# A change to a kernel

A Trainium2 kernel in raw Bass. Each change is traced through the code before it is run; then its result is given, and at the end why.

## The inputs

From the reference program:

~~~python
kernel_name = 'mk_gnn_resnorm_d1_gnn_r8_304728'
_drawn_inputs = setup_inputs
def setup_inputs(seed: int=0):
    np.random.seed(seed)
    _w = jnp.asarray
    def _rec_inputs():
        import jax
        import jax.numpy as jnp
        _gk = jax.random.key(seed)
        x = -0.000202 + 1 * jax.random.normal(jax.random.fold_in(_gk, 1), (12500, 64), jnp.float32)
        src = jax.random.randint(jax.random.fold_in(_gk, 2), (400000,), 0, 12500, jnp.int32)
        dst = jax.random.randint(jax.random.fold_in(_gk, 3), (400000,), 0, 12500, jnp.int32)
        _o = jnp.argsort(dst, stable=True)
        src = src[_o]
        dst = dst[_o]
        edge_attr_16 = 0.000196303 + 1.00016 * jax.random.normal(jax.random.fold_in(_gk, 11), (400000, 16), jnp.float32)
        return (x, src, dst, edge_attr_16)
    x, src, dst, edge_attr_16 = _rec_inputs()
    def _L0_gnn_setup():
        import jax, jax.numpy as jnp
        import numpy as np
        N_NODES = 12500
        N_EDGES = 200000
        HIDDEN = 64
        EDGE_DIM = 16
        key = jax.random.key(seed)
        ks = jax.random.split(key, 9)
        x = jax.random.normal(ks[0], (N_NODES, HIDDEN), dtype=jnp.float32)
        edge_index = jax.random.randint(ks[1], (2, N_EDGES), 0, N_NODES, dtype=jnp.int32)
        edge_attr = jax.random.normal(ks[2], (N_EDGES, EDGE_DIM), dtype=jnp.float32)
        s1 = 1.0 / np.sqrt(HIDDEN * 2 + EDGE_DIM)
        s2 = 1.0 / np.sqrt(HIDDEN)
        s3 = 1.0 / np.sqrt(HIDDEN * 2)
        W1 = jax.random.uniform(ks[3], (HIDDEN * 2 + EDGE_DIM, HIDDEN), jnp.float32, -s1, s1)
        b1 = jax.random.uniform(ks[4], (HIDDEN,), jnp.float32, -s1, s1)
        W2 = jax.random.uniform(ks[5], (HIDDEN, HIDDEN), jnp.float32, -s2, s2)
        b2 = jax.random.uniform(ks[6], (HIDDEN,), jnp.float32, -s2, s2)
        W3 = jax.random.uniform(ks[7], (HIDDEN * 2, HIDDEN), jnp.float32, -s3, s3)
        b3 = jax.random.uniform(ks[8], (HIDDEN,), jnp.float32, -s3, s3)
        return {'x': x, 'edge_index': edge_index, 'edge_attr': edge_attr, 'W1': W1, 'b1': b1, 'W2': W2, 'b2': b2, 'W3': W3, 'b3': b3}
    _L0_gnn_all = _L0_gnn_setup()
    _L0_gnn_in = {k: v for k, v in _L0_gnn_all.items() if k in ('W1', 'b1', 'W2', 'b2', 'W3', 'b3')}
    del _L0_gnn_all
    return {'x': x, 'src': src, 'dst': dst, 'edge_attr_16': edge_attr_16, 'L0_gnn_W1': _L0_gnn_in['W1'], 'L0_gnn_b1': _L0_gnn_in['b1'], 'L0_gnn_W2': _L0_gnn_in['W2'], 'L0_gnn_b2': _L0_gnn_in['b2'], 'L0_gnn_W3': _L0_gnn_in['W3'], 'L0_gnn_b3': _L0_gnn_in['b3']}
def setup_inputs(seed=0):
    import zlib
    import numpy as np
    out = dict(_drawn_inputs(seed))
    spreads = {}
    factors = {}
    for name, (base, spread) in spreads.items():
        noise = np.random.default_rng([zlib.crc32(name.encode()), seed]).standard_normal(out[name].shape)
        drawn = base * np.exp(spread * noise) if base else spread * noise
        out[name] = jnp.asarray(drawn.astype(out[name].dtype))
    for name, factor in factors.items():
        out[name] = (out[name] * factor).astype(out[name].dtype)
    return out
~~~

## The kernel

This version passes the check below. Parts that the changes do not touch are left out, as marked.

~~~python
import concourse.bass as bass
import concourse.mybir as mybir
from contextlib import ExitStack
def gnn_layer(nc, x, src, dst, edge_attr, W1, b1, W2, b2, W3, b3, out):
    F32, I32, F32R = mybir.dt.float32, mybir.dt.int32, mybir.dt.float32r
    ALU, ACT, AX = mybir.AluOpType, mybir.ActivationFunctionType, mybir.AxisListType
    P = 128
    N, H = x.shape
    E, D = edge_attr.shape
    T = 8
    HT = T // 2
    G = P * T
    FULL = E // G
    TT = (E - FULL * G) // P
    assert 0 < TT < T and E == FULL * G + TT * P and 2 * H == P and T * D == P
    NG = FULL + 1
    WIN = P - H - D
    LASTW = N - WIN
    IOTA = slice(WIN, 2 * WIN)
    OH, XS, EA = slice(0, WIN), slice(WIN, WIN + H), slice(WIN + H, P)
    NT = -(-N // P)
    NPAD = NT * P
    N0 = (NT - 1) * P
    NREM = N - N0
    EPS = 1e-5
    C = HT * P
    B = 24
    BODIES = FULL // B
    S = 12
    CH = 8
    RING = 3
    NW = 6
    LEAD = 3
    CHUNKS = FULL // CH
    assert B % S == 0 and B == CH * RING and B % NW == 0 and FULL - CHUNKS * CH < CH - 1 and FULL > BODIES * B
    LT = B * G * N // (E * P)
    LN = LT * P
    PER_GROUP = LN // B
    LOTS = BODIES - 1
    LAST_T = NT - LOTS * LT
    SETTLED = 4
    LOT_READ, LOT_SUM, LOT_ZC, LOT_SILU, LOT_MEAN, LOT_SQ, LOT_STD, LOT_NORM, LOT_STORE = 8, 9, 10, 11, 12, 13, 14, 15, 17
    assert LN % B == 0 and LAST_T == T and LT < T and SETTLED <= LOT_READ
    QF = FULL // P
    QR = FULL - QF * P
    Q = QF + 1
    PER_BODY = 12
    PICKED = T - 1
    PARTS = 2
    HB = C // H
    ROUNDS = 2
    PLACES = ROUNDS * HB
    SETS = -(-NT // PLACES)
    PLACE_MASK = P * (PLACES - 1)
    PIECES = [(r, c) for r in range(ROUNDS) for c in range(SETS) if c * PLACES + r * HB < NT]
    NP = len(PIECES)
    assert P * PLACES * (1 << (SETS - 1).bit_length()) > NPAD and PER_BODY % 2 == 0
    AFTER_SUMS, AFTER_SECOND, AFTER_FIRST = range(3)
    SPOTS = 3 * B
    def spot(piece):
        return piece * SPOTS // (PER_BODY * NP)
    KEY_MASK = sum(P * PLACES << i for i in range((SETS - 1).bit_length())) + P - 1
    BEGUN = [spot(i * NP) for i in range(PER_BODY)]
    HALF = [spot(i * NP + sum(r == 0 for r, _ in PIECES) - 1) for i in range(PER_BODY)]
    ENDED = [spot(i * NP + NP - 1) for i in range(PER_BODY)]
    KEYED = [min(h + 1, e) for h, e in zip(HALF, ENDED)]
    TARGET = [e // 3 + 3 for e in ENDED]
    assert len(set(t % B for t in TARGET)) == PER_BODY and max(TARGET) < B + S
    FIRST_PICK, BODY_OF = min(TARGET), {t % B: i for i, t in enumerate(TARGET)}
    def picked(g):
        i = BODY_OF.get(g % B)
        return i is not None and 0 <= (g - TARGET[i]) // B < BODIES
    def tiles_of(g):
        return TT if g == FULL else T - picked(g)
    def rows_landed(k, v):
        def upto(g):
            return sum(tiles_of(h) for h in range(g % S, g + 1, S))
        if isinstance(k, int):
            return 16 * upto(k * B + v)
        each = upto(2 * B + v) - upto(B + v)
        assert all(upto(q * B + v) == upto(B + v) + (q - 1) * each for q in range(1, BODIES) if q * B + v < FULL)
        return k * (16 * each) + 16 * (upto(B + v) - each)
    ctx = ExitStack()
    with ctx:
        def sb(name, shape, dt=F32):
            return ctx.enter_context(nc.sbuf_tensor(name, shape, dt))
        def pb(name, banks=()):
            return ctx.enter_context(nc.psum_tensor(name, [P, *banks, C], F32))
        def sem(name):
            return ctx.enter_context(nc.semaphore(name))
        node_d = nc.dram_tensor("node_terms", [NPAD, 2 * H], F32, kind="Internal").ap()
        sums = sb("sums", [P, NPAD])
        parts = sb("parts", [P, PARTS, NT, H], F32R)
        edge_in = sb("edge_in", [P, S, T, P])
        src_i = sb("src_i", [P, RING, CH, T], I32)
        dst_i = sb("dst_i", [P, RING, CH, T], I32)
        ea = sb("ea", [P, RING, CH, T * D])
        dst_g = sums[:, 0:Q * G].bitcast(I32).rearrange("p (q e) -> p q e", e=G)
        xs = sums[:, Q * G:Q * G + NT * H].rearrange("p (k f) -> p k f", f=H)
        at_first, at_last = (sums[:, Q * G + NT * H + i * G:Q * G + NT * H + (i + 1) * G] for i in range(2))
        assert (Q + 2) * G + NT * H <= NPAD
        ident = sb("ident", [P, P])
        iota = sb("iota", [P, P])
        ones = sb("ones", [P, P])
        zero_col = sb("zero_col", [P, 1])
        w_in = sb("w_in", [P, NW, H])
        w_dst = sb("w_dst", [P, H])
        w_node = sb("w_node", [P, 2, 2, H])
        b_node = sb("b_node", [P, 2, H])
        w2_bd = sb("w2_bd", [P, P])
        w3a = sb("w3a", [P, H])
        b1_col = sb("b1_col", [P, 1])
        b2_rep = sb("b2_rep", [P, H])
        base_bc = sb("base_bc", [P, Q * P])
        base_i = sb("base_i", [1, Q * P], I32)
        no_node = sb("no_node", [P, T], I32)
        hi = sb("hi", [P, Q])
        lo = sb("lo", [P, Q])
        base_g = sb("base_g", [P, Q])
        base_diag = sb("base_diag", [P, Q, P])
        early = sb("early", [P, Q])
        outside = sb("outside", [P, 2])
        outside_all = sb("outside_all", [2, 1])
        flags_i = sb("flags_i", [2, 1], I32)
        tail_dst = sb("tail_dst", [P, TT], I32)
        tail_ends = sb("tail_ends", [P, 2, TT])
        ends = sb("ends", [P, Q + 1])
        ends_all = sb("ends_all", [P, 1])
        key_of = sb("key_of", [P, SETS])
        place_of = sb("place_of", [P, PLACES])
        find_i = sb("find_i", [P, 2], I32)
        find = sb("find", [P, 2])
        key_diag = sb("key_diag", [P, P])
        hot_place = [sb("hot_place0", [P, 2, HB]), sb("hot_place1", [P, 2, HB], I32)]
        kept = sb("kept", [P, HB, H])
        rows_T = sb("rows_T", [P, 2, SETS, P], F32R)
        dst_rel = sb("dst_rel", [P, 2, T])
        in_T = sb("in_T", [P, 2, C])
        h_T = sb("h_T", [P, C])
        msg = sb("msg", [P, HT, 2, H])
        beyond = sb("beyond", [P, 4, T])
        masked = sb("masked", [P, C])
        every = sb("every", [P, H])
        pair = sb("pair", [P, 2, 2, H])
        lot_T = sb("lot_T", [P, LN])
        y = sb("y", [P, T, H])
        term = sb("term", [P, T, H])
        total = sb("total", [P, T])
        var = sb("var", [P, T])
        rstd = sb("rstd", [P, T])
        tables = sb("tables", [P, 1])
        done_mark = sb("done_mark", [1, 1])
        in_ps = pb("in_ps", (2,))
        z1_ps = pb("z1_ps")
        z2_ps = pb("z2_ps")
        agg_ps = pb("agg_ps")
        pick_ps = [pb("pick_ps0"), pb("pick_ps1")]
        upd_ps = pb("upd_ps")
        s_zeroed = sem("zeroed")
        s_ident = sem("ident_made")
        s_const = sem("iotas_made")
        s_dst_g = sem("dst_g_loaded")
        s_x = sem("x_loaded")
        s_w = sem("weights_loaded")
        s_chk = sem("check_step")
        s_base = sem("base_spread")
        s_out_T = sem("outside_transposed")
        s_flag = sem("general_known")
        s_split = sem("split_step")
        s_xT = sem("x_transposed")
        s_xTc = sem("x_T_copied")
        s_node = sem("node_terms_done")
        s_nodec = sem("node_terms_copied")
        s_noded = [sem("node_terms_stored0"), sem("node_terms_stored1")]
        s_clear = sem("sums_cleared")
        s_src = [sem(f"src_loaded{q}") for q in range(RING)]
        s_dst = [sem(f"dst_loaded{q}") for q in range(RING)]
        s_ea = [sem(f"ea_loaded{q}") for q in range(RING)]
        s_tail = sem("tail_src_loaded")
        s_tail_dst = sem("tail_dst_loaded")
        s_tail_ea = sem("tail_ea_loaded")
        s_win = [sem(f"window_loaded{w}") for w in range(NW)]
        s_xg = [sem(f"x_gathered{s}") for s in range(S)]
        s_eac = sem("ea_placed")
        s_rel = sem("dst_rel_made")
        s_oh = sem("onehot_made")
        s_in_T = sem("edge_in_transposed")
        s_in_c = sem("edge_in_copied")
        s_z1 = sem("z1_done")
        s_h = sem("h_done")
        s_z2 = sem("z2_done")
        s_biased = sem("z2_biased")
        s_msg = sem("messages_done")
        s_cut = sem("tail_cut")
        s_every = sem("tiles_summed")
        s_masked = sem("messages_masked")
        s_other = sem("second_node_summed")
        s_pair = sem("pair_made")
        s_agg = sem("window_summed")
        s_added = sem("window_added")
        s_find = sem("find_step")
        s_diag = sem("key_diag_made")
        s_keys = sem("keys_spread")
        s_rowsT = sem("rows_T_made")
        s_round = sem("round_done")
        s_picked = sem("rows_picked")
        s_row = sem("picked_tile_made")
        a_clear = sem("any_cleared")
        a_load = sem("any_loaded")
        a_gath = [sem("any_x_src_gathered"), sem("any_x_dst_gathered")]
        a_eac = sem("any_ea_placed")
        a_rel = sem("any_dst_rel_made")
        a_T = sem("any_edge_in_transposed")
        a_Tc = sem("any_edge_in_copied")
        a_z1 = sem("any_z1_done")
# ... lines 216 to 223 left out
            def __init__(self, of):
                self.term, self.x = sem(f"{of}_term_loaded"), sem(f"{of}_x_loaded")
                self.read, self.summed, self.z3 = sem(f"{of}_read"), sem(f"{of}_summed"), sem(f"{of}_z3_done")
                self.upd, self.res, self.tot = sem(f"{of}_update_done"), sem(f"{of}_residual_added"), sem(f"{of}_features_summed")
                self.cen, self.sq, self.sqr = sem(f"{of}_centred"), sem(f"{of}_squared"), sem(f"{of}_squares_summed")
                self.var, self.std, self.rstd = sem(f"{of}_variance_done"), sem(f"{of}_std_done"), sem(f"{of}_rstd_done")
                self.norm, self.out = sem(f"{of}_normalised"), sem(f"{of}_stored")
# ... lines 231 to 233 left out
        ANY = 2
        SRC, DST = 0, 1
        REST = CHUNKS * CH
# ... lines 237 to 249 left out
        BANKS = [(k, min(k + HT, NT)) for k in range(0, NT, HT)]
# ... lines 251 to 253 left out
        def row(w):
            return w.rearrange("(a n) -> a n", a=1)
        def column(w):
            return w.rearrange("(n a) -> n a", a=1)
        msg_all = msg[:, :, :, :].rearrange("p c a f -> p (c a f)")
        def done(k, v):
            return k * B + (v + 1)
        def ring(v):
            return v // CH % RING, v % CH
        def loaded(k, v):
            return k * 16 + 16 * (v // B + 1)
        @block.sync
        def _(sp):
            def load_chunk(c, q):
                sp.dma_start(src_i[:, q, :, :], src_c[c]).then_inc(s_src[q], 16)
                sp.dma_start(dst_i[:, q, :, :], dst_c[c]).then_inc(s_dst[q], 16)
                sp.dma_start(ea[:, q, :, :], ea_c[c]).then_inc(s_ea[q], 16)
            def load_rest(q):
                many = FULL - REST
                sp.dma_start(src_i[:, q, 0:many, :], src_r).then_inc(s_src[q], 16)
                sp.dma_start(dst_i[:, q, 0:many, :], dst_r).then_inc(s_dst[q], 16)
                sp.dma_start(ea[:, q, 0:many, :], ea_r).then_inc(s_ea[q], 16)
                sp.dma_start(src_i[:, q, many, 0:TT], src_t).then_inc(s_tail, 16)
                sp.dma_start(dst_i[:, q, many, 0:TT], dst_t).then_inc(s_tail_dst, 16)
                sp.dma_start(dst_i[:, q, many, TT:T], no_node[:, TT:T]).then_inc(s_tail_dst, 16)
                sp.dma_start(ea[:, q, many, 0:TT * D], ea_t).then_inc(s_tail_ea, 16)
# ... lines 280 to 305 left out
            def load_window(g, w):
                at = sp.value_load(base_i[0:1, bass.ds(g, 1)], min_val=0, max_val=LASTW)
                sp.dma_start(w_in[OH, w, :], node_d[bass.ds(at, WIN), 0:H]).then_inc(s_win[w], 16)
            def load_lot(n, b):
                sp.wait_ge(lots.out, n * 16 + 16)
                sp.dma_start(y[:, 0:LT, :], x[bass.ds(b * LN, LN), :].rearrange("(k p) f -> p k f", p=P)).then_inc(lots.x, 16)
                sp.dma_start(term[:, 0:LT, :],
                             node_d[bass.ds(b * LN, LN), H:2 * H].rearrange("(k p) f -> p k f", p=P)).then_inc(lots.term, 16)
            def store_lot(n, b):
                sp.wait_ge(lots.norm, n + 1)
                sp.dma_start(out[bass.ds(b * LN, LN), :].rearrange("(k p) f -> p k f", p=P), y[:, 0:LT, :]).then_inc(lots.out, 16)
            def body(k, with_lot=True, last=False):
                for u in range(B):
                    if with_lot and u == 0:
                        load_lot(k - 1, k - 1)
                    sp.wait_ge(s_z1, done(k, u))
                    load_window(k * B + (u + NW), u % NW)
                    if u % CH == CH - 1:
                        if not last:
                            load_chunk(k * RING + (RING + u // CH), u // CH)
                        elif u < CH:
                            load_rest(u // CH)
                    if with_lot and u == LOT_STORE:
                        store_lot(k - 1, k - 1)
            def redo(first):
                with sp.Fori(0, LOTS) as b:
                    load_lot(b + first, b)
                    store_lot(b + first, b)
                sp.wait_ge(lots.out, 16 * (first + LOTS + 1))
# ... lines 335 to 356 left out
                def load_any(g):
                    sp.dma_start(src_i[:, 0, 0, :], src_v[g]).then_inc(a_load, 16)
                    sp.dma_start(dst_i[:, 0, 0, :], dst_v[g]).then_inc(a_load, 16)
                    sp.dma_start(ea[:, 0, 0, :], ea_v[g]).then_inc(a_load, 16)
# ... lines 361 to 380 left out
        def _(pool):
# ... lines 382 to 393 left out
            def gather(indices, to_slot, tiles, arrived):
                for t in range(tiles):
                    pool.indirect_dma_start(
                        out=edge_in[:, to_slot, t, XS], out_offset=None, in_=x[:, :],
                        in_offset=bass.IndirectOffsetOnAxis(ap=indices[:, t:t + 1], axis=0),
                    ).then_inc(arrived, 16)
            def fill(k, v, tiles):
                q, column_of = ring(v)
                if column_of == 0:
                    pool.wait_ge(s_src[q], loaded(k, v))
                    pool.nop(nofuse=True)
                gather(src_i[:, q, column_of, :], v % S, tiles, s_xg[v % S])
# ... lines 406 to 410 left out
                def refill(k, v, tiles):
                    pool.wait_ge(s_in_T, done(k, v - S))
                    pool.nop(nofuse=True)
                    fill(k, v, tiles)
# ... lines 415 to 424 left out
                def gather_both(tiles):
                    gather(src_i[:, 0, 0, :], SRC, tiles, a_gath[SRC])
                    gather(dst_i[:, 0, 0, :], DST, tiles, a_gath[DST])
# ... lines 428 to 434 left out
        def _(act):
            act.wait_ge(s_zeroed, 2)
            loads = [(w_in[XS, w, :], W1[0:H, :]) for w in range(NW)]
            loads += [(w_in[EA, w, :], W1[2 * H:2 * H + D, :]) for w in range(NW)]
            loads += [(w_dst[XS, :], W1[H:2 * H, :])]
            for a in range(2):
                half = slice(a * H, a * H + H)
# ... lines 442 to 455 left out
            def place_ea(k, v, tail=False):
                q, column_of = ring(v)
                act.wait_ge(s_ea[q], loaded(k, v))
                if tail:
                    act.wait_ge(s_tail_ea, 16)
                nc.scalar.copy(edge_in[:, v % S, :, EA],
                               ea[:, q, column_of, :].rearrange("p (t d) -> p t d", d=D)).then_inc(s_eac, 1)
            def copy_inputs(k, v):
                act.wait_ge(s_in_T, done(k, v))
                nc.scalar.copy(in_T[:, :, :], in_ps[:, :, :]).then_inc(s_in_c, 1)
            def first_silu(k, v):
                act.wait_ge(s_z1, done(k, v))
                nc.scalar.activation(h_T[:, :], z1_ps[:, :], ACT.Silu, bias=b1_col[:, :]).then_inc(s_h, 1)
            def second_silu(k, v):
                act.wait_ge(s_biased, done(k, v))
                nc.scalar.activation(z2_ps[:, :], z2_ps[:, :], ACT.Silu, bias=zero_col[:, :]).then_inc(s_msg, 1)
# ... lines 472 to 474 left out
            def read_lot(n, b):
                nc.scalar.copy(lot_T[:, :], sums[:, bass.ds(b * LN, LN)]).then_inc(lots.read, 1)
            def update(of, n, m):
                act.wait_ge(of.summed, n + 1)
                nc.scalar.activation(term[:, 0:m, :], term[:, 0:m, :], ACT.Silu, bias=zero_col[:, :]).then_inc(of.upd, 1)
            def deviation(of, n, m):
                act.wait_ge(of.var, n + 1)
                nc.scalar.activation(rstd[:, 0:m], var[:, 0:m], ACT.Sqrt).then_inc(of.std, 1)
                nc.scalar.activation(tables[:, :], zero_col[:, :], ACT.Silu, bias=zero_col[:, :])
            def step(k, u, with_lot=False):
                copy_inputs(k, u + 1)
                if not (isinstance(k, int) and k * B + u + LEAD > FULL):
                    place_ea(k, u + LEAD, tail=isinstance(k, int) and k * B + u + LEAD == FULL)
                second_silu(k, u)
                if with_lot and u == LOT_READ:
                    act.wait_ge(s_added, k * B + SETTLED)
                    read_lot(k - 1, k - 1)
                if with_lot and u == LOT_SILU:
                    update(lots, k - 1, LT)
                if with_lot and u == LOT_STD:
                    deviation(lots, k - 1, LT)
                first_silu(k, u + 1)
            def redo(first):
                with act.Fori(0, LOTS) as b:
                    act.wait_ge(s_sums, 1)
                    read_lot(b + first, b)
                    update(lots, b + first, LT)
                    deviation(lots, b + first, LT)
# ... lines 503 to 517 left out
            with act.Else():
                def any_group(g, loaded_to, tiles):
                    act.wait_ge(a_load, loaded_to)
                    nc.scalar.copy(edge_in[:, SRC, 0:tiles, EA],
                                   ea[:, 0, 0, 0:tiles * D].rearrange("p (t d) -> p t d", d=D)).then_inc(a_eac, 1)
                    act.wait_ge(a_z1, g + 1)
                    nc.scalar.activation(h_T[:, :], z1_ps[:, :], ACT.Silu, bias=b1_col[:, :]).then_inc(a_h, 1)
                    act.wait_ge(a_biased, g + 1)
                    nc.scalar.activation(msg_all, msg_all, ACT.Silu, bias=zero_col[:, :]).then_inc(a_msg, 1)
# ... lines 527 to 534 left out
        def _(dve):
            steps = [0]
            def step_of(ins):
                ins.then_inc(s_chk, 1)
                steps[0] += 1
                dve.wait_ge(s_chk, steps[0])
# ... lines 541 to 564 left out
            nc.vector.tensor_sub(early[:, :], early[:, :], base_g[:, :])
            step_of(nc.vector.scalar_tensor_tensor(out=hi[:, :], in0=hi[:, :], scalar=float(1 - WIN), in1=lo[:, :],
                                                   op0=ALU.add, op1=ALU.max))
            nc.vector.tensor_reduce(outside[:, 0:1], hi[:, :], AX.X, ALU.max)
            step_of(nc.vector.tensor_tensor(early[:, :], early[:, :], hi[:, :], ALU.max))
            def at_ends(dst_of, first, last, n, out_of):
                for to, of in ((first, 0), (last, n - 1)):
                    ins = nc.vector.tensor_tensor(to, dst_of, dst_of[:, :, of:of + 1].to_broadcast(dst_of.shape), ALU.is_equal)
                step_of(ins)
                step_of(nc.vector.tensor_tensor(first, first, last, ALU.max))
                return nc.vector.tensor_reduce(out_of, first, AX.XY, ALU.min)
            for q in range(Q):
                step_of(at_ends(dst_g[:, q, :].rearrange("p (r t) -> p r t", t=T), at_first.rearrange("p (r t) -> p r t", t=T),
                                at_last.rearrange("p (r t) -> p r t", t=T), T, ends[:, q:q + 1]))
            step_of(at_ends(tail_dst[:, :].unsqueeze(1), tail_ends[:, 0:1, :], tail_ends[:, 1:2, :], TT, ends[:, Q:Q + 1]))
            step_of(nc.vector.tensor_reduce(ends_all[:, :], ends[:, :], AX.X, ALU.min))
            step_of(nc.vector.tensor_scalar(ends_all[:, :], ends_all[:, :], -1.0, 1.0, ALU.mult, ALU.add))
            step_of(nc.vector.tensor_tensor(outside[:, 0:1], outside[:, 0:1], ends_all[:, :], ALU.max))
            step_of(nc.vector.tensor_reduce(outside[:, 1:2], early[:, :], AX.X, ALU.max))
            dve.wait_ge(s_out_T, 1)
            step_of(nc.vector.tensor_reduce(outside_all[:, :], z2_ps[0:2, 0:P], AX.X, ALU.max))
            dve.wait_ge(s_base, 1)
            nc.vector.tensor_copy(base_bc[:, :], z1_ps[:, 0:Q * P])
            step_of(nc.vector.tensor_copy(base_i[:, :], z1_ps[0:1, 0:Q * P]))
            nc.vector.tensor_scalar(flags_i[:, :], outside_all[:, :], 0.0, None, ALU.is_gt).then_inc(s_flag, 1)
            dve.wait_ge(s_x, 16 * 2)
            dve.wait_ge(s_w, 16 * n_weights)
            for n, (a, b) in enumerate(BANKS):
                first, second = (parts[:, i, a:b, :] for i in range(PARTS))
                nc.vector.tensor_copy(first, xs[:, a:b, :]).then_inc(s_split, 1)
                dve.wait_ge(s_split, n * 2 + 1)
                nc.vector.tensor_sub(second, xs[:, a:b, :], first).then_inc(s_split, 1)
                dve.wait_ge(s_node, n + 1)
                if n >= 2:
                    dve.wait_ge(s_noded[n % 2], 16 * (n // 2))
                nc.vector.tensor_add(staged[n % 2][:, 0:(b - a) * P].rearrange("p (k c) -> p k c", c=P),
                                     pick_ps[n % 2][:, 0:(b - a) * P].rearrange("p (k c) -> p k c", c=P),
                                     b_node[:, :, :].rearrange("p a f -> p (a f)").unsqueeze(1).to_broadcast([P, b - a, P])
                                     ).then_inc(s_nodec, 1)
            dve.wait_ge(s_split, 2 * len(BANKS))
            nc.vector.memset(sums[:, 0:NPAD // 2], 0.0).then_inc(s_clear, 1)
            def window_start(g):
                return dve.value_load(base_i[0:1, bass.ds(g, 1)], min_val=0, max_val=LASTW)
            def prepare(k, v, tail=False):
                q, column_of = ring(v)
                dve.wait_ge(s_dst[q], loaded(k, v))
                if tail:
                    dve.wait_ge(s_tail_dst, 16 * 2)
                nc.vector.tensor_scalar(dst_rel[:, v % 2, :], dst_i[:, q, column_of, :], base_bc[:, bass.ds(k * B + v, 1)], None,
                                        ALU.subtract).then_inc(s_rel, 1)
                dve.wait_ge(s_rel, done(k, v))
                nc.vector.tensor_scalar(beyond[:, v % 4, :], dst_rel[:, v % 2, :], dst_rel[:, v % 2, 0:1], None, ALU.is_gt)
                nc.vector.tensor_tensor(
                    edge_in[:, v % S, :, OH], agg_ps[:, IOTA].unsqueeze(1).to_broadcast([P, T, WIN]),
                    dst_rel[:, v % 2, :].unsqueeze(2).to_broadcast([P, T, WIN]), ALU.is_equal).then_inc(s_oh, 1)
            def bias_z2():
                return nc.vector.tensor_add(msg[:, :, :, :].rearrange("p c a f -> p (c a) f"),
                                            z2_ps[:, :].rearrange("p (k f) -> p k f", f=H),
                                            b2_rep[:, :].unsqueeze(1).to_broadcast([P, T, H]))
            def add_bias(k, v):
                dve.wait_ge(s_z2, done(k, v))
                z2 = z2_ps[:, :].rearrange("p (k f) -> p k f", f=H)
                nc.vector.tensor_add(z2, z2, b2_rep[:, :].unsqueeze(1).to_broadcast([P, T, H])).then_inc(s_biased, 1)
            def pair_messages(k, v, tail=False):
                dve.wait_ge(s_msg, done(k, v))
                if tail:
                    for tile in range(TT, T):
                        at = tile % HT * P + tile // HT * H
                        ins = nc.vector.memset(z2_ps[:, at:at + H], 0.0)
                    ins.then_inc(s_cut, 1)
                    dve.wait_ge(s_cut, 1)
                nc.vector.tensor_reduce(every[:, :], z2_ps[:, :].rearrange("p (k f) -> p f k", f=H),
                                        AX.X, ALU.add).then_inc(s_every, 1)
                nc.vector.tensor_mul(masked[:, :].rearrange("p (c a f) -> p c a f", a=2, f=H),
                                     z2_ps[:, :].rearrange("p (c a f) -> p c a f", a=2, f=H),
                                     beyond[:, v % 4, :].rearrange("p (a c) -> p c a", a=2).unsqueeze(3).to_broadcast([P, HT, 2, H])
                                     ).then_inc(s_masked, 1)
                dve.wait_ge(s_masked, done(k, v))
                nc.vector.tensor_reduce(pair[:, v % 2, 1, :], masked[:, :].rearrange("p (k f) -> p f k", f=H),
                                        AX.X, ALU.add).then_inc(s_other, 1)
                dve.wait_ge(s_every, done(k, v))
                dve.wait_ge(s_other, done(k, v))
                nc.vector.tensor_sub(pair[:, v % 2, 0, :], every[:, :], pair[:, v % 2, 1, :]).then_inc(s_pair, 1)
            def add_messages(k, v):
                at = window_start(k * B + v)
                dve.wait_ge(s_agg, done(k, v))
                window = sums[:, bass.ds(at, WIN)]
                nc.vector.tensor_add(window, window, agg_ps[:, OH]).then_inc(s_added, 1)
            def find_rows(k, i):
                v = TARGET[i % PER_BODY] + i // PER_BODY * B
                n = k * PER_BODY + i
                q, column_of = ring(v)
                dve.wait_ge(s_src[q], loaded(k, v))
                of = src_i[:, q, column_of, PICKED:PICKED + 1]
                nc.vector.tensor_scalar(find_i[:, 0:1], of, KEY_MASK, None, ALU.bitwise_and).then_inc(s_find, 1)
                nc.vector.tensor_scalar(find_i[:, 1:2], of, PLACE_MASK, None, ALU.bitwise_and).then_inc(s_find, 1)
                dve.wait_ge(s_find, n * 3 + 2)
                nc.vector.tensor_copy(find[:, :], find_i[:, :]).then_inc(s_find, 1)
                dve.wait_ge(s_find, n * 3 + 3)
                nc.vector.tensor_scalar(key_diag[:, :], ident[:, :], find[:, 0:1], None, ALU.mult).then_inc(s_diag, 1)
                for r in range(ROUNDS):
                    nc.vector.tensor_tensor(hot_place[r][:, i % 2, :], place_of[:, r * HB:r * HB + HB],
                                            find[:, 1:2].to_broadcast([P, HB]), ALU.is_equal)
            def make_rows(k, i):
                n = k * PER_BODY + i
                dve.wait_ge(s_keys, n + 1)
                nc.vector.tensor_tensor(rows_T[:, i % 2, :, :], pick_ps[0][:, 0:P].unsqueeze(1).to_broadcast([P, SETS, P]),
                                        key_of[:, :].unsqueeze(2).to_broadcast([P, SETS, P]), ALU.is_equal).then_inc(s_rowsT, 1)
            def pick(k, i, r):
                n = k * PER_BODY + i
                dve.wait_ge(s_round, n * ROUNDS + (r + 1))
                rows = pick_ps[r][:, :].rearrange("p (k f) -> p k f", f=H)
                hot = hot_place[r][:, i % 2, :].unsqueeze(2).to_broadcast([P, HB, H])
                if r == 0:
                    nc.vector.tensor_mul(kept[:, :, :], rows, hot).then_inc(s_picked, 1)
                else:
                    dve.wait_ge(s_picked, n * ROUNDS + 1)
                    dve.nop(nofuse=True)
                    nc.vector.copy_predicated(kept[:, :, :], hot, rows).then_inc(s_picked, 1)
            def place_rows(k, i):
                n = k * PER_BODY + i
                dve.wait_ge(s_picked, n * ROUNDS + ROUNDS)
                nc.vector.tensor_reduce(edge_in[:, TARGET[i] % S, PICKED, XS], kept[:, :, :].rearrange("p k f -> p f k"),
                                        AX.X, ALU.add).then_inc(s_row, 1)
            def beside(k, u, place):
                for i in range(PER_BODY):
                    if HALF[i] == 3 * u + place:
                        pick(k, i, 0)
                    if ENDED[i] == 3 * u + place:
                        pick(k, i, 1)
                        place_rows(k, i)
                    if BEGUN[i] == 3 * u + place:
                        find_rows(k, i + 1)
                    if KEYED[i] == 3 * u + place:
                        make_rows(k, i + 1)
            dve.wait_ge(s_clear, 2)
            dve.wait_ge(s_flag, 1)
            general = dve.value_load(flags_i[0:1, 0:1], min_val=0, max_val=1)
            late = dve.value_load(flags_i[1:2, 0:1], min_val=0, max_val=1)
            def add_term(of, n, m):
                dve.wait_ge(of.z3, n + 1)
                dve.wait_ge(of.term, n * 16 + 16)
                nc.vector.tensor_add(term[:, 0:m, :], term[:, 0:m, :],
                                     upd_ps[:, 0:m * H].rearrange("p (k f) -> p k f", f=H)).then_inc(of.summed, 1)
            def mean(of, n, m, x_loaded):
                dve.wait_ge(of.upd, n + 1)
                dve.wait_ge(of.x, x_loaded)
                nc.vector.tensor_add(y[:, 0:m, :], y[:, 0:m, :], term[:, 0:m, :]).then_inc(of.res, 1)
                dve.wait_ge(of.res, n + 1)
                nc.vector.tensor_reduce(total[:, 0:m], y[:, 0:m, :], AX.X, ALU.add).then_inc(of.tot, 1)
            def squares(of, n, m):
                dve.wait_ge(of.tot, n + 1)
                nc.vector.scalar_tensor_tensor(out=y[:, 0:m, :], in0=total[:, 0:m].unsqueeze(2).to_broadcast([P, m, H]),
                                               scalar=-1.0 / H, in1=y[:, 0:m, :], op0=ALU.mult, op1=ALU.add).then_inc(of.cen, 1)
                dve.wait_ge(of.cen, n + 1)
                nc.vector.tensor_mul(term[:, 0:m, :], y[:, 0:m, :], y[:, 0:m, :]).then_inc(of.sq, 1)
            def variance(of, n, m):
                dve.wait_ge(of.sq, n + 1)
                nc.vector.tensor_reduce(var[:, 0:m], term[:, 0:m, :], AX.X, ALU.add).then_inc(of.sqr, 1)
                dve.wait_ge(of.sqr, n + 1)
                nc.vector.tensor_scalar(var[:, 0:m], var[:, 0:m], 1.0 / H, EPS, ALU.mult, ALU.add).then_inc(of.var, 1)
            def normalise(of, n, m):
                dve.wait_ge(of.std, n + 1)
                nc.vector.reciprocal(rstd[:, 0:m], rstd[:, 0:m]).then_inc(of.rstd, 1)
                dve.wait_ge(of.rstd, n + 1)
                nc.vector.tensor_mul(y[:, 0:m, :], y[:, 0:m, :],
                                     rstd[:, 0:m].unsqueeze(2).to_broadcast([P, m, H])).then_inc(of.norm, 1)
            def step(k, u, first=False, with_picks=True, with_lot=False):
                if with_lot and u == LOT_READ + 1:
                    dve.wait_ge(lots.read, k)
                if not (first and u == 0):
                    add_messages(k, u - 1)
                if with_picks:
                    beside(k, u, AFTER_SUMS)
                add_bias(k, u)
                at = u + LEAD
                if not (isinstance(k, int) and k * B + at > FULL):
                    prepare(k, at, tail=isinstance(k, int) and k * B + at == FULL)
                if with_picks:
                    beside(k, u, AFTER_SECOND)
                if with_lot and u == LOT_ZC:
                    add_term(lots, k - 1, LT)
                if with_lot and u == LOT_MEAN:
                    mean(lots, k - 1, LT, k * 16)
                if with_lot and u == LOT_SQ:
                    squares(lots, k - 1, LT)
                if with_lot and u == LOT_SQ + 1:
                    variance(lots, k - 1, LT)
                if with_lot and u == LOT_NORM:
                    normalise(lots, k - 1, LT)
                pair_messages(k, u)
                if with_picks:
                    beside(k, u, AFTER_FIRST)
            def redo(first):
                with dve.Fori(0, LOTS) as b:
                    add_term(lots, b + first, LT)
                    mean(lots, b + first, LT, (b + first) * 16 + 16)
                    squares(lots, b + first, LT)
                    variance(lots, b + first, LT)
                    normalise(lots, b + first, LT)
# ... lines 765 to 786 left out
            with dve.Else():
                any_tiles = edge_in[:, ANY, :, :]
                def any_group(g, loaded_to, tiles):
                    if tiles < T:
# ... lines 791 to 811 left out
                for s in range(S):
                    dve.wait_ge(s_xg[s], 16 * tiles_of(s))
                nc.vector.memset(edge_in[:, SRC:DST + 1, :, :], 0.0).then_inc(a_clear, 1)
                with dve.Fori(0, FULL) as g:
                    any_group(g, g * 48 + 48, T)
# ... lines 817 to 826 left out
        def _(pe):
            pe.wait_ge(s_ident, 2)
            pe.wait_ge(s_chk, 2)
            nc.tensor.matmul(z1_ps[:, 0:Q * P], ones[:, :], base_diag[:, :, :].rearrange("p q c -> p (q c)"),
                             start=True, stop=True).then_inc(s_base, 1)
            pe.wait_ge(s_chk, 9 + 3 * (Q + 1))
            nc.tensor.transpose(z2_ps[0:2, 0:P], outside[:, :], ident[:, :]).then_inc(s_out_T, 1)
            pe.wait_ge(s_x, 16 * 2)
            pe.wait_ge(s_w, 16 * n_weights)
            for n in range(len(BANKS) + 1):
                if n < len(BANKS):
                    a, b = BANKS[n]
                    if n >= 2:
                        pe.wait_ge(s_xTc, n - 1)
                    for j in range((b - a) // 2):
                        last = nc.tensor.transpose(in_ps[:, n % 2, j * P:(j + 1) * P],
                                                   xs[:, a + 2 * j:a + 2 * j + 2, :].rearrange("p k f -> p (k f)"), ident[:, :])
                    last.then_inc(s_xT, 1)
                if n:
                    a, b = BANKS[n - 1]
                    pe.wait_ge(s_xTc, n)
                    if n >= 3:
                        pe.wait_ge(s_nodec, n - 2)
                    for j in range((b - a) // 2):
                        last = nc.tensor.matmul(pick_ps[(n - 1) % 2][:, j * 2 * P:(j + 1) * 2 * P],
                                                in_T[:, (n - 1) % 2, j * P:(j + 1) * P],
                                                w_node[:, :, :, :].rearrange("p a b f -> p (a b f)"), start=True, stop=True)
                    last.then_inc(s_node, 1)
            pe.wait_ge(s_nodec, len(BANKS))
            pe.wait_ge(s_flag, 1)
            def transpose_tiles(s):
                for t in range(T):
                    last = nc.tensor.transpose(in_ps[:, t // HT, t % HT * P:(t % HT + 1) * P],
                                               edge_in[:, s, t, :], ident[:, :])
                return last
            def transpose_inputs(k, v):
                pe.wait_ge(s_oh, done(k, v))
                pe.wait_ge(s_eac, done(k, v))
                pe.wait_ge(s_xg[v % S], rows_landed(k, v))
                i = BODY_OF.get(v % B)
                if i is not None and (not isinstance(k, int) or picked(k * B + v)):
                    pe.wait_ge(s_row, (k + (v - TARGET[i]) // B) * PER_BODY + (i + 1))
                transpose_tiles(v % S).then_inc(s_in_T, 1)
            def first_layer(k, v):
                pe.wait_ge(s_win[v % NW], k * (16 * (B // NW)) + 16 * (v // NW + 1))
                pe.wait_ge(s_in_c, done(k, v))
                nc.tensor.matmul(z1_ps[0:H, :], w_in[:, v % NW, :], in_T[:, 0, :], start=True, stop=True)
                nc.tensor.matmul(z1_ps[H:P, :], w_in[:, v % NW, :], in_T[:, 1, :], start=True, stop=True).then_inc(s_z1, 1)
            def by_edges():
                for c in range(HT):
                    last = nc.tensor.matmul(z2_ps[:, c * P:(c + 1) * P], h_T[:, c * P:(c + 1) * P], w2_bd[:, :],
                                            start=True, stop=True)
                return last
            def second_layer(k, v):
                pe.wait_ge(s_h, done(k, v))
                by_edges().then_inc(s_z2, 1)
            def sum_messages(k, v, tail=False):
                pe.wait_ge(s_pair, done(k, v))
                for i, tile in ((0, 0), (1, TT - 1 if tail else T - 1)):
                    last = nc.tensor.matmul(agg_ps[i * H:(i + 1) * H, OH], pair[:, v % 2, i, :], edge_in[:, v % S, tile, OH],
                                            start=True, stop=True)
                last.then_inc(s_agg, 1)
            def spread_keys(k, i):
                n = k * PER_BODY + i
                if not (isinstance(k, int) and n == 0):
                    pe.wait_ge(s_picked, n * ROUNDS - 1)
                pe.wait_ge(s_diag, n + 1)
                nc.tensor.matmul(pick_ps[0][:, 0:P], ones[:, :], key_diag[:, :], start=True, stop=True).then_inc(s_keys, 1)
            def pick_piece(k, i, piece):
                n = k * PER_BODY + i
                r, c = PIECES[piece]
                a = c * PLACES + r * HB
                b = min(NT, a + HB)
                if piece == 0:
                    pe.wait_ge(s_rowsT, n + 1)
                done_with = (r, c + 1) not in PIECES
                for j in range(PARTS):
                    last = nc.tensor.matmul(pick_ps[r][:, 0:(b - a) * H], rows_T[:, i % 2, c, :],
                                            parts[:, j, a:b, :].rearrange("p k f -> p (k f)"),
                                            start=(c == 0 and j == 0), stop=(done_with and j == PARTS - 1))
                if done_with:
                    last.then_inc(s_round, 1)
            def beside(k, u, place):
                for piece in range(PER_BODY * NP):
                    if spot(piece) == 3 * u + place:
                        pick_piece(k, piece // NP, piece % NP)
                for i in range(PER_BODY):
                    if KEYED[i] == 3 * u + place:
                        spread_keys(k, i + 1)
            general = pe.value_load(flags_i[0:1, 0:1], min_val=0, max_val=1)
            late = pe.value_load(flags_i[1:2, 0:1], min_val=0, max_val=1)
            def update(of, n, m, lot):
                for t in range(m):
                    last = nc.tensor.matmul(upd_ps[:, t * H:(t + 1) * H], lot[:, t * P:(t + 1) * P], w3a[:, :],
                                            start=True, stop=True)
                last.then_inc(of.z3, 1)
            def step(k, u, first=False, with_picks=True, with_lot=False):
                transpose_inputs(k, u + 1)
                if not (first and u == 0):
                    sum_messages(k, u - 1)
                if with_picks:
                    beside(k, u, AFTER_SUMS)
                second_layer(k, u)
                if with_picks:
                    beside(k, u, AFTER_SECOND)
                if with_lot and u == LOT_SUM:
                    pe.wait_ge(lots.read, k)
                    update(lots, k - 1, LT, lot_T)
                first_layer(k, u + 1)
                if with_picks:
                    beside(k, u, AFTER_FIRST)
            def redo(first):
                with pe.Fori(0, LOTS) as b:
                    pe.wait_ge(lots.read, b + (first + 1))
                    update(lots, b + first, LT, lot_T)
                pe.wait_ge(lots.summed, first + LOTS)
            with pe.If(general == 0):
                spread_keys(0, 0)
                transpose_inputs(0, 0)
                first_layer(0, 0)
                for u in range(B):
                    step(0, u, first=True)
                with pe.Fori(1, BODIES) as k:
                    for u in range(B):
                        step(k, u, with_lot=True)
                for u in range(FULL - BODIES * B):
                    step(BODIES, u, with_picks=False)
                sum_messages(0, FULL - 1)
                second_layer(0, FULL)
                sum_messages(0, FULL, tail=True)
                pe.wait_ge(lots.summed, LOTS)
                with pe.If(late == 1):
                    redo(LOTS)
            with pe.Else():
                def any_group(g, gathered):
                    pe.wait_ge(a_eac, g + 1)
                    for ends, w in ((SRC, w_in[:, 0, :]), (DST, w_dst[:, :])):
                        pe.wait_ge(a_gath[ends], gathered)
                        transpose_tiles(ends).then_inc(a_T, 1)
                        pe.wait_ge(a_Tc, g * 2 + (ends + 1))
                        for half in range(2):
                            last = nc.tensor.matmul(z1_ps[half * H:(half + 1) * H, :], w, in_T[:, half, :],
                                                    start=(ends == SRC), stop=(ends == DST))
                    last.then_inc(a_z1, 1)
                    pe.wait_ge(a_h, g + 1)
                    by_edges().then_inc(a_z2, 1)
                    pe.wait_ge(a_msg, g + 1)
                    pe.nop(nofuse=True)
                    with pe.Fori(0, NT) as k:
                        pe.wait_ge(a_oh, g * NT + k + 1)
                        for t in range(T):
                            last = nc.tensor.matmul(agg_ps[H:P, 0:P], msg[:, t % HT, t // HT, :], edge_in[:, ANY, t, :],
                                                    start=(t == 0), stop=(t == T - 1))
                        last.then_inc(a_agg, 1)
# ... lines 981 to 986 left out
_INS = ["x", "src", "dst", "edge_attr_16", "L0_gnn_W1", "L0_gnn_b1", "L0_gnn_W2", "L0_gnn_b2", "L0_gnn_W3", "L0_gnn_b3"]
def kernel(**inputs):
# ... lines 989 to 994 left out
    for name in _INS:
        a = _np.ascontiguousarray(inputs[name])
        arrays[f"in_{name}_dram"] = a
        args.append(nc.dram_tensor(f"in_{name}_dram", a.shape, _mybir.dt.from_np(a.dtype), kind="ExternalInput").ap())
    out = nc.dram_tensor("out_0_dram", inputs["x"].shape, _mybir.dt.float32, kind="ExternalOutput").ap()
# ... lines 1000 to 1003 left out
~~~

## The check

Each version is built for the chip and then run in the instruction-level simulator with its race detector on. The run must end, and the outputs must be finite and agree with the reference within bounds. A version can fail by a data race, a semaphore race, a deadlock, NaN or inf, wrong values, a read of memory that it has not written, or a refusal by the build. The simulator fills memory that was never written with NaN and refuses most reads of bytes that still belong to an earlier tile.

## Change 1, to the kernel above

~~~diff
--- before.py
+++ after.py
@@ -44,7 +44,7 @@
     QF = FULL // P
     QR = FULL - QF * P
     Q = QF + 1
-    PER_BODY = 12
+    PER_BODY = 16
     PICKED = T - 1
     PARTS = 2
     HB = C // H
@@ -132,14 +132,14 @@
         find = sb("find", [P, 2])
         key_diag = sb("key_diag", [P, P])
         hot_place = [sb("hot_place0", [P, 2, HB]), sb("hot_place1", [P, 2, HB], I32)]
-        kept = sb("kept", [P, HB, H])
+        kept = sb("kept", [P, H, HB])
         rows_T = sb("rows_T", [P, 2, SETS, P], F32R)
         dst_rel = sb("dst_rel", [P, 2, T])
         in_T = sb("in_T", [P, 2, C])
         h_T = sb("h_T", [P, C])
         msg = sb("msg", [P, HT, 2, H])
         beyond = sb("beyond", [P, 4, T])
-        masked = sb("masked", [P, C])
+        masked = sb("masked", [P, H, T])
         every = sb("every", [P, H])
         pair = sb("pair", [P, 2, 2, H])
         lot_T = sb("lot_T", [P, LN])
@@ -635,12 +635,12 @@
                     dve.wait_ge(s_cut, 1)
                 nc.vector.tensor_reduce(every[:, :], z2_ps[:, :].rearrange("p (k f) -> p f k", f=H),
                                         AX.X, ALU.add).then_inc(s_every, 1)
-                nc.vector.tensor_mul(masked[:, :].rearrange("p (c a f) -> p c a f", a=2, f=H),
+                nc.vector.tensor_mul(masked[:, :, :].rearrange("p f (c a) -> p c a f", a=2),
                                      z2_ps[:, :].rearrange("p (c a f) -> p c a f", a=2, f=H),
                                      beyond[:, v % 4, :].rearrange("p (a c) -> p c a", a=2).unsqueeze(3).to_broadcast([P, HT, 2, H])
                                      ).then_inc(s_masked, 1)
                 dve.wait_ge(s_masked, done(k, v))
-                nc.vector.tensor_reduce(pair[:, v % 2, 1, :], masked[:, :].rearrange("p (k f) -> p f k", f=H),
+                nc.vector.tensor_reduce(pair[:, v % 2, 1, :], masked[:, :, :],
                                         AX.X, ALU.add).then_inc(s_other, 1)
                 dve.wait_ge(s_every, done(k, v))
                 dve.wait_ge(s_other, done(k, v))
@@ -675,16 +675,17 @@
                 dve.wait_ge(s_round, n * ROUNDS + (r + 1))
                 rows = pick_ps[r][:, :].rearrange("p (k f) -> p k f", f=H)
                 hot = hot_place[r][:, i % 2, :].unsqueeze(2).to_broadcast([P, HB, H])
+                kept_rows = kept[:, :, :].rearrange("p f k -> p k f")
                 if r == 0:
-                    nc.vector.tensor_mul(kept[:, :, :], rows, hot).then_inc(s_picked, 1)
+                    nc.vector.tensor_mul(kept_rows, rows, hot).then_inc(s_picked, 1)
                 else:
                     dve.wait_ge(s_picked, n * ROUNDS + 1)
                     dve.nop(nofuse=True)
-                    nc.vector.copy_predicated(kept[:, :, :], hot, rows).then_inc(s_picked, 1)
+                    nc.vector.copy_predicated(kept_rows, hot, rows).then_inc(s_picked, 1)
             def place_rows(k, i):
                 n = k * PER_BODY + i
                 dve.wait_ge(s_picked, n * ROUNDS + ROUNDS)
-                nc.vector.tensor_reduce(edge_in[:, TARGET[i] % S, PICKED, XS], kept[:, :, :].rearrange("p k f -> p f k"),
+                nc.vector.tensor_reduce(edge_in[:, TARGET[i] % S, PICKED, XS], kept[:, :, :],
                                         AX.X, ALU.add).then_inc(s_row, 1)
             def beside(k, u, place):
                 for i in range(PER_BODY):
~~~

### Trace

1. Hunks, in order. (a) `PER_BODY = 12` becomes 16: moves `BEGUN`, `HALF`, `ENDED`, `KEYED`, `TARGET`, `BODY_OF`, `picked`, `tiles_of`, `rows_landed`, and the spots at which PE and DVE touch `pick_ps[0]`, `pick_ps[1]`, `rows_T`, `key_diag` and `kept`. (b) `kept` becomes [P, 64, 8]. (c) `masked` becomes [P, 64, 8]. (d) The masked multiply writes through "p f (c a) -> p c a f", and the reduce reads `masked` directly. (e) `pick` writes `kept` through "p f k -> p k f". (f) `place_rows` reduces `kept` directly.

2. Constants. N=12500 gives NT=98, C=512, HB=8, PLACES=16, SETS=7. Round 0 has c=0..6 (7 pieces); round 1 has c=0..5, since 6*16+8=104 is not below 98 (6 pieces). NP=13. FULL=390, TT=5, BODIES=16. SPOTS=72, so `spot(piece)` is piece*72//208, formerly piece*72//156.

3. New schedule: BEGUN = 0,4,9,13,18,22,...,63,67. HALF = 2,6,11,15,20,24,...,65,69. ENDED = 4,8,13,17,22,26,...,67,71. KEYED = 3,7,12,16,...,66,70. TARGET = e//3+3 = 4,5,7,8,10,11,13,14,16,17,19,20,22,23,25,26. Modulo 24 these are sixteen distinct values (the last two become 1 and 2), and max 26 < 36. 16 is even. The asserts hold. `FIRST_PICK` stays 4.

4. Does the assert in `rows_landed` hold? For v=1..24 and q=2..15, each body adds groups (q-1)*24+v+12 and q*24+v, which run from 37 to 384. Residues 1 and 2 are picked from 25 and 26 up to 385 and 386, and the others from their own target for 16 bodies, so the increments are equal. The assert closes. The pool lines that choose the tile count are left out, so they are not judged.

5. Is a source column still present when `find_rows` reads it? The find for i+1 runs in step BEGUN[i]//3 = 0,1,3,4,6,7,... for targets 5,7,8,10,11,13,..., five or six steps ahead. A chunk is reloaded after z1 of its last group, for example 7. That z1 needs `s_oh` of 7, made by `prepare` in DVE step 4, while target 7 is read in step 1. The last find of body 15 has v=28: it waits for `s_src[0]` 15*16+32=272. One first load, 15 body loads and the rest load give 17*16=272, and column 4 is below the six loaded. Both counts are met.

6. Layouts. `masked` has 64*8=512 elements as before; element (c,a,f) lands at f*8+2c+a, so the reduce over the last axis sums the same eight tiles. `kept` element (k,f) lands at f*8+k, and the multiply, the predicated copy and the reduce agree on this. The partition is still dim 0 and all later steps stay within the row. The outputs are fp32 SBUF and each instruction has at most one PSUM tensor input. The values are unchanged and no space is added.

7. Row arrival: `place_rows` for pick i runs in DVE step ENDED//3, and PE wants the row in `transpose_inputs(TARGET)`, two steps later. For i=1 the row is made in step 2 and wanted for v=5 in PE step 4. The DVE work there depends on PE pieces of spot 8 or earlier. No cycle.

8. `pick_ps[0]` reuse: `spread_keys` for i+1 waits `s_picked` >= 2(n+1)-1 = 2n+1, that is, after round 0 of pick n. Its first piece waits `s_rowsT`, so DVE has read the keys. This bank is closed by explicit waits.

9. `pick_ps[1]` reuse: what orders `pick(k, i, 1)`, which reads all of `pick_ps[1]`, before piece 7 of pick i+1, the first round-1 matmul with `start=True`? `pick_piece` waits only `if piece == 0: pe.wait_ge(s_rowsT, n + 1)`. That `make_rows(i+1)` sits at KEYED[i], before ENDED[i] in DVE order, so it does not cover the read. `spread_keys(i+2)` comes after piece 7. Only the step pipeline can order it.

10. The old spacing: the read was at spot 6i+5, DVE step 2i+1 after `pair_messages`; piece 7 of i+1 was at spot 6i+9, PE step 2i+3 after sums. Before it PE ran `sum_messages(k, 2i+2)`, waiting `s_pair` of group 2i+2, which DVE raises one step past the read. Ordered.

11. The new spacing for even i, for example i=0: the read is at spot 4, DVE step 1 `AFTER_SECOND`, before `pair_messages(k, 1)`. Piece 13+7=20 has spot 1440//208=6, PE step 2 `AFTER_SUMS`, after `sum_messages` has waited for `s_pair` of 1. `place_rows` also waited for the copy's completion on `s_picked`. Ordered.

12. The new spacing for odd i, for example i=1: the read is at spot 8, DVE step 2 `AFTER_FIRST`, after `pair_messages(k, 2)` has raised `s_pair` to 3. Piece 26+7=33 has spot 2376//208=11, PE step 3 `AFTER_FIRST`. PE waits before it:
 - `transpose_inputs(0, 4)`: `s_oh` of 4 comes from DVE step 1; `s_row` is for pick 0, raised in DVE step 1; `s_eac` is ACT; `s_xg` is the gathers.
 - `sum_messages(0, 2)`: `s_pair` >= 3, raised before the read in DVE order.
 - piece 26 at spot 9: `s_rowsT` >= 3, from `make_rows(2)` at spot 7, before the read at spot 8.
 - `second_layer(0, 3)`: `s_h` of 3, which ACT raises after `second_silu(2)`; that needs `s_biased` of 2, again earlier than the read.
 - `first_layer(0, 4)`: `s_win` and `s_in_c` of 4; ACT's copy waits `s_in_T` and follows `first_silu(3)`.

13. Could the DVE side force order by what it does next? After spot 8 it does `add_messages(0, 2)`, then `add_bias(0, 3)`. `s_biased` of 3 reaches PE only in PE step 4, after piece 33, for example through `second_silu(3)`, `first_silu(4)` and `s_h` of 4. Pieces 32, 33 and 34 all have spot 11, with no wait between the last round-0 matmul and the first round-1 one. So nothing orders the `copy_predicated` read of `pick_ps[1]` for pick 1 against the matmul that restarts that bank for pick 2.

14. Repeats: for i=2j+1 the read is at spot 9j+8 and the write at 9j+11, the same pair of places in steps 3j+2 and 3j+3. At the wrap, i=15 reads at 71, step 23 `AFTER_FIRST`, and piece 7 of the next body's pick 0 is at spot 2, step 0 `AFTER_FIRST`. The same gap. The Trainium skill's PSUM page says a TensorE write and a VectorE read on one bank and quadrant need semaphore guarding; none remains.

15. Remaining buffers. `rows_T[i % 2]`: `make_rows(i+1)` follows `pick(i-1, 1)`, which waited `s_round` for the last piece of i-1. `key_diag`: find(i+1) follows `make_rows(i)`, which waited `s_keys`. `kept`: the reduce that reads it waits for `s_picked`, and before its next write DVE waits in `pair_messages` for `s_masked` of a multiply issued after the reduce. Nothing earlier fails.

16. Weighing. The layout edits, counts and asserts hold. The packing to sixteen picks per body removes the step that had implicitly ordered bank `pick_ps[1]`. The unordered pair exists in the first body on the main path, independent of data within it. Values might come out right if DVE keeps pace, but a race detector should report the pair. The forecast is a data race between PE piece 33 and DVE's second-round pick of i=1.

Verdict before the run: it fails with a data race (chance of passing: 7 in 100).

### Result

The version failed with a data race.

~~~text
PsumBankConflict: PSUM bank conflict (core 0): PE WRITE(pick_ps1) and the earlier DVE READ(pick_ps1) both use PSUM bank 6, partitions 0-31, and nothing orders them: the earlier instruction is DVE instruction #191 and engine PE is only synchronized with DVE instructions through #190.
Prior Instruction I-4308 : DVE CopyPredicated out=[dt.float32@kept_set:[[512, 128], [1, 8], [8, 64]]] in=[dt.int32@hot_place1_set+8:[[16, 128], [1, 8], [0, 64]], dt.float32@pick_ps1_set:[[512, 128], [1, 512]]]  update:S[rows_picked]++1
Current Instruction I-7512 :  PE Matmult out=[dt.float32@pick_ps1_set:[[512, 128], [1, 512]]] in=[dt.float32r@parts_set+512:[[12544, 128], [1, 512]], dt.float32r@rows_T_set:[[1792, 128], [1, 128]]] start_tensor_calc=True stop_tensor_calc=False tile_size=(128, 128) tile_position=(0, 0) 
~~~

## Trying a fix

Steps 12 to 14 found it: DVE instruction #191, `CopyPredicated`, reads `pick_ps1` with PE synchronized only through #190 when the `start_tensor_calc=True` matmul rewrites bank 6. The repair must make each pick's first second-round piece wait for `s_picked` to reach `n * ROUNDS`.

~~~diff
--- before.py
+++ after.py
@@ -901,4 +901,6 @@
                 if piece == 0:
                     pe.wait_ge(s_rowsT, n + 1)
+                if r == 1 and c == 0 and not (isinstance(k, int) and n == 0):
+                    pe.wait_ge(s_picked, n * ROUNDS)
                 done_with = (r, c + 1) not in PIECES
                 for j in range(PARTS):
~~~

`s_picked` reaches 2n exactly when pick n-1 finishes its second round, so the bank's reader ends before its next writer. DVE's copy at spot 8 needs PE pieces only through spot 8, while PE waits at spot 11: no cycle. Pick n's own increments come later on DVE, after `place_rows` waited for 2n, so no semaphore race. The unprinted Pool tile counts for sixteen picks remain the main risk. Chance of passing: 86 in 100.

The patched version passed the check.

The pass confirms the guard and the new schedule and layouts in the simulator, not on a chip, where the patched version was not run. The patch cures the fault and keeps all the hunks. "make each pick's first second-round piece wait" asks too much: before pick 0 of body 0 `pe.wait_ge(s_nodec, len(BANKS))` already covers DVE's setup reads of `pick_ps[1]`, and at odd picks step 11's order already holds. No other place needs mending: `spread_keys` guards `pick_ps[0]`.

## Why change 1 failed

Deciding rule: one engine's write to a PSUM bank needs a wait that is met only after the other engine's last read of that bank and quadrant. It comes from the Trainium skill's PSUM page, which asks for a semaphore guard by bank and quadrant. Before the change only the spacing of picks protected these lines, through `s_pair` as step 10 recounts and also through `s_row`: `transpose_inputs` waited for the row of pick i at the start of PE step 2i+3, and DVE made that row after the read. The same page says that a TensorE write meeting a VectorE read raises `PSUM_COLLISION` and corrupts the read, so a chip is exposed too; not run there.

The trace in hindsight. Steps 9 and 12 decided it: the missing round-1 wait, then the PE waits before piece 33, none of which needs DVE's read at spot 8. Their arithmetic holds, and step 16 forecast the pair that the run reported. Step 5 rested on left-out lines for the "one first load", and step 12 partly so for the gathers behind `s_xg`. Step 4 left the Pool tile choice open; the patched version passed with sixteen picks and the new `kept` and `masked` layouts, which settles them together in the simulator.

To carry over. When a change moves work within a software pipeline, recompute for each reused PSUM bank where its last read and the next write by another engine fall, for every case of the index (here both parities and the wrap). Check that some wait on the writing engine is met only after that read.
